# A change to a kernel

A Trainium2 kernel in Tile. Each change is traced through the code before it is run; then its result is given, and at the end why.

## The inputs

From the reference program:

~~~python
kernel_name = 'mk_cond_seq_d4_seqx_r4_2796f5'
~~~

The reference program's inputs, by name, type and shape:

~~~text
x: float32 [4, 512, 288]
cond_1152: float32 [4, 288]
L0_cond_w_adaln: float32 [288, 1728]
L0_cond_b_adaln: float32 [1728]
L0_cond_w_qkv: float32 [288, 864]
L0_cond_b_qkv: float32 [864]
L0_cond_w_proj: float32 [288, 288]
L0_cond_b_proj: float32 [288]
L0_cond_w_gate: float32 [288, 4]
L0_cond_w1: float32 [4, 288, 1152]
L0_cond_b1: float32 [4, 1152]
L0_cond_w2: float32 [4, 1152, 288]
L0_cond_b2: float32 [4, 288]
L1_cond_W_qkv: float32 [288, 864]
L1_cond_b_qkv: float32 [864]
L1_cond_W_proj: float32 [288, 288]
L1_cond_b_proj: float32 [288]
L1_cond_W_fc1: float32 [288, 1152]
L1_cond_b_fc1: float32 [1152]
L1_cond_W_fc2: float32 [1152, 288]
L1_cond_b_fc2: float32 [288]
L1_cond_W_ada: float32 [288, 1728]
L1_cond_b_ada: float32 [1728]
L2_cond_qkv_w: float32 [288, 864]
L2_cond_qkv_b: float32 [864]
L2_cond_proj_w: float32 [288, 288]
L2_cond_proj_b: float32 [288]
L2_cond_fc1_w: float32 [288, 1152]
L2_cond_fc1_b: float32 [1152]
L2_cond_fc2_w: float32 [1152, 288]
L2_cond_fc2_b: float32 [288]
L2_cond_ada_w: float32 [288, 1728]
L2_cond_ada_b: float32 [1728]
L3_cond_qkv_w: float32 [288, 864]
L3_cond_qkv_b: float32 [864]
L3_cond_out_w: float32 [288, 288]
L3_cond_out_b: float32 [288]
L3_cond_w1: float32 [288, 1152]
L3_cond_b1: float32 [1152]
L3_cond_w2: float32 [1152, 288]
L3_cond_b2: float32 [288]
L3_cond_ada_w: float32 [288, 1728]
L3_cond_ada_b: float32 [1728]
~~~

## The kernel

This version passes the check below. Parts that the changes do not touch are left out, as marked.

~~~python
from contextlib import ExitStack
import numpy as np
import concourse.bass as bass
import concourse.tile as tile
from concourse import mybir
from concourse._compat import with_exitstack
from concourse.masks import make_identity
F32 = mybir.dt.float32
AF = mybir.ActivationFunctionType
ALU = mybir.AluOpType
AX = mybir.AxisListType
B, S, C = 4, 512, 288
NH, HD = 16, 18
NE = 4
FF = 4 * C
P = 128
KP = 96
NK = C // KP
HP = 32
HG = P // HP
NG = NH // HG
NT = B * S // P
TB = S // P
# ... lines 24 to 26 left out
ONE = HD
SCALE = HD**-0.5
# ... lines 29 to 32 left out
CX = KF * P + NR * RC
HO = HD + 1
UQ = 2 * HG * HO
NQ = NG * UQ
NQB = -(-NQ // P)
LEAD = 6
N_UNITS = B * NG
N_STEPS = N_UNITS * TB
ATT_GAPS = 2 * (LEAD + N_STEPS + 1)
MLP_GAPS = 2 * NF
BT = 2 * P
N_BLOCKS = 2 * B * S // BT + NE - 1
# ... lines 45 to 52 left out
def tile_dit_blocks(ctx: ExitStack, tc: tile.TileContext, x_in, cond_t, sel_den, sel_b, w_gate, layers, out):
    nc = tc.nc
    const = ctx.enter_context(tc.tile_pool(name="const", bufs=1))
    wpool = ctx.enter_context(tc.tile_pool(name="wpool", bufs=1))
    work = ctx.enter_context(tc.tile_pool(name="work", bufs=2))
    small = ctx.enter_context(tc.tile_pool(name="small", bufs=2))
    psum = ctx.enter_context(tc.tile_pool(name="psum", bufs=1, space=bass.MemoryType.PSUM))
    dram = ctx.enter_context(tc.tile_pool(name="dram", bufs=2, space=bass.MemoryType.DRAM))
    ctx.enter_context(tc.manual_schedule())
    banks = psum.tile([P, 8, 512], F32, name="banks")
    n_layers = len(layers)
    flow = {"now": 0, "turn": 0, "others": (6, 7), "credit": 0.0, "rate": 0.0}
    chain, beside = [], []
    ready = {}
    products, lanes, loads, spreads, casts, moves = [], [], [], [], [], []
    open_product, open_lane, open_load, open_spread, open_cast, open_move = [], [], [], [], [], []
    WAIT = "wait"
# ... lines 70 to 72 left out
    def mark(key, delay=1):
        ready[key] = flow["now"] + delay
    def other():
        flow["turn"] += 1
        free = flow["others"]
        return banks[:, free[flow["turn"] % len(free)], :]
    def task(where, due, reads, gen):
        where.append((due, reads, gen))
        where.sort(key=lambda item: item[0])
    def take(where, late_only, slack=0):
        for i, (due, reads, gen) in enumerate(where):
# ... lines 84 to 113 left out
        before = flow["turn"]
# ... lines 115 to 140 left out
    def follow(used):
        flow["credit"] = min(flow["credit"] + flow["rate"], 3.0)
        bank = [not used]
        def piece(item):
            if item[1]:
                if not bank[0]:
                    return False
                bank[0] = item[1] = False
            cost = next(item[0], None)
            if cost is None:
                (chain if item in chain else beside).remove(item)
# ... lines 152 to 155 left out
            if cost is WAIT:
# ... lines 157 to 159 left out
        for item in beside + chain:
            if item[1]:
                piece(item)
        for item in list(beside):
# ... lines 164 to 167 left out
        for item in list(chain):
            while flow["credit"] > 0 and piece(item):
                pass
    def rebase(start):
        for key in ready:
            ready[key] += start - flow["now"]
        flow["now"] = start
    def close():
        us = 0.0
        while open_product:
# ... lines 178 to 181 left out
            if took is WAIT:
# ... lines 183 to 190 left out
                open_product.pop()
    silu_c = const.tile([P, KF + 1, B], F32, name="silu_c")
    nc.sync.dma_start(silu_c[:, :KF, :], cond_t[: KF * P, :].rearrange("(k p) b -> p k b", p=P))
    nc.sync.dma_start(silu_c[:RC, KF, :], cond_t[KF * P :, :])
    x = const.tile([P, NT, C], F32, name="x")
    wg = const.tile([P, KF + 1, NE], F32, name="wg")
    ident = const.tile([P, P], F32, name="ident")
    make_identity(nc, ident)
    ones = const.tile([P, P], F32, name="ones")
# ... lines 200 to 210 stand in the diff
    nc.scalar.activation(silu_c[:RC, KF], silu_c[:RC, KF], AF.Silu)
    w_att = {l: {} for l in range(n_layers)}
    def load_attention(l):
        w, t = layers[l], w_att[l]
        wqk = wpool.tile([P, NK, NQ + C], F32, tag="wqk", name=f"wqk{l}")
        if l == OVER_HEADS:
            wqk = t["wqkv"] = wqk[:, :, : 3 * C]
            nc.sync.dma_start(wqk[:KP], w["wqkv"].rearrange("(k p) f -> p k f", p=KP))
            nc.sync.dma_start(wqk[KP : KP + 1, NK - 1, :], w["bqkv"])
        else:
            src = w["wqk"].rearrange("(k p) s (h d) -> p k s h d", p=KP, d=HP)
            bias = w["bqk"].rearrange("(o j d) s g -> o s g j d", o=1, d=HP)
            t["wqk"] = wqk[:, :, :NQ]
            wv = t["wv"] = wqk[:, :, NQ:]
            def load_unit(g, queue):
                for s in range(2):
                    at = slice(g * UQ + s * HG * HO, g * UQ + (s + 1) * HG * HO)
                    for k in range(NK):
                        queue.dma_start(
                            wqk[:KP, k, at].rearrange("p (j d) -> p j d", d=HO),
                            src[:, k, s, g * HG : (g + 1) * HG, :HO],
                        )
                    queue.dma_start(
                        wqk[KP : KP + 1, NK - 1, at].rearrange("p (j d) -> p j d", d=HO), bias[:, s, g, :, :HO]
                    )
                mark(("loaded", l, g), 6)
            def load_values():
                nc.sync.dma_start(wv[:KP], w["wv"].rearrange("(k p) f -> p k f", p=KP))
                nc.sync.dma_start(wv[KP : KP + 1, NK - 1, :], w["bv"])
            def load_whole(n):
                whole = work.tile([P, NK * S], F32, tag="hm", bufs=4, name="whole").rearrange(
                    "p (g k s f) -> p g k s f", g=n, k=NK, s=2
                )
                rows = w["wqk"].rearrange("(k p) s (g f) -> p k s g f", p=KP, f=P)
                for g in range(n):
                    for s in range(2):
                        nc.sync.dma_start(whole[:KP, g, :, s, :], rows[:, :, s, g, :])
                        nc.sync.dma_start(
                            whole[KP : KP + 1, g, NK - 1, s, :], w["bqk"][:, s, g : g + 1].rearrange("p o -> o p")
                        )
                return whole
            t["load unit"], t["load values"], t["load whole"] = load_unit, load_values, load_whole
            if l > 0:
                for g in range(NG):
# ... lines 255 to 257 left out
                    if l == OVER_HEADS + 1 and g < NG - 1:
                        for _ in range(5):
                            yield WAIT
        mark(("loaded", l), 6)
        yield 0.0
    def load_projection(l):
        w, t = layers[l], w_att[l]
        wp = wpool.tile([P, NG, C], F32, tag="wp", name=f"wp{l}")
        t["wp"] = wp
        if l == OVER_HEADS:
            nc.sync.dma_start(wp[:KP, :NK, :], w["wp"].rearrange("(k p) f -> p k f", p=KP))
            nc.sync.dma_start(wp[KP : KP + 1, NK - 1, :], w["bp"])
        else:
# ... lines 271 to 283 stand in the diff
        rows = src.rearrange("o r (i j c) -> j r (o i) c", i=3, j=3)
        for j in range(3):
            nc.sync.dma_start(rest[j * RC : (j + 1) * RC], rows[j])
        return rest
    def load_mlp(l, e):
        w = layers[l]
        f = 3 * P
        t = w_mlp[l, e] = {"w1": [], "w2": []}
        for i in range(NF // 3):
            full = wpool.tile([P, KF, f], F32, tag="w1", bufs=4, name=f"w1_{l}_{e}_{i}")
            cols = slice(i * f, (i + 1) * f)
# ... lines 295 to 297 left out
            t["w1"].append((full, rest[:, i, :]))
            w2 = wpool.tile([P, 3, C], F32, tag="w2", bufs=4, name=f"w2_{l}_{e}_{i}")
            nc.sync.dma_start(w2, w["w2"][e, cols, :].rearrange("(n p) c -> p n c", p=P))
            t["w2"].append(w2)
            if i == 1:
# ... lines 303 to 305 left out
                nc.sync.dma_start(t["b2"], w["b2"][e : e + 1, :].to_broadcast([P, C]))
            yield 0.0
    mods, gates, gate_rows, rows_of, w_mod = {}, {}, {}, {}, {}
    def load_modulation(l, half, kinds, tag):
        w = layers[l]
        for kind in kinds:
            wa = w_mod[l, half, kind] = (wpool if tag == "w2" else work).tile(
# ... lines 313 to 316 left out
            at = slice((3 * half + kind) * C, (3 * half + kind + 1) * C)
            nc.sync.dma_start(wa[:, :KF, :], w["wada"][: KF * P, at].rearrange("(k p) f -> p k f", p=P))
            nc.sync.dma_start(wa[:RC, KF, :], w["wada"][KF * P :, at])
            nc.sync.dma_start(
                w_mod[l, half][kind * HP : kind * HP + B, :], w["bada"][:, at].partition_broadcast(B)
            )
            mark(("ada", l, half, kind), 6)
            yield WAIT
    def mod_product(l, half, kinds):
# ... lines 326 to 330 left out
        for k in range(KF + 1):
            rows = slice(0, P if k < KF else RC)
            for kind in kinds:
                nc.tensor.matmul(
                    pr[kind * HP : kind * HP + B, :C], silu_c[rows, k, :],
                    w_mod[l, half, kind][rows, k, :], start=k == 0, stop=k == KF,
                )
        for kind in kinds:
            at = slice(kind * HP, kind * HP + B)
# ... lines 340 to 349 left out
    def modulation(l, half, kinds=range(3)):
        mod_product(l, half, kinds)
        if (l, half) == (0, 1):
            scale = rows_of[l, half][HP : HP + B, :C]
# ... lines 354 to 385 left out
    def gating(l, half):
        gate = gates[l, half] = wpool.tile([P, B, C], F32, tag=f"gate{half}", name=f"gate_{l}_{half}")
        nc.sync.dma_start(
            gate.rearrange("p b c -> p (b c)"),
            gate_rows[l, half].rearrange("(o b) c -> o (b c)", o=1).to_broadcast([P, B * C]),
        )
        mark(("gate", l, half), 8)
        yield 0.0
    tokens_mod = {}
    def token_modulation(b):
        tokens_mod[b] = [work.tile([P, C], F32, tag="ho", bufs=2, name=f"mod_{k}_{b}") for k in range(2)]
        for kind in range(2):
            nc.sync.dma_start(tokens_mod[b][kind], tokens_mod["rows"][kind][b : b + 1, :].to_broadcast([P, C]))
        mark(("token mod", b), 8)
        yield 0.0
    xh, ht = {}, {}
    held = []
    def norm(l, half, b):
        key = (l, half, b)
# ... lines 405 to 413 left out
        if scalar:
# ... lines 415 to 417 left out
            nc.gpsimd.tensor_tensor(off, mv[:, :, 0], rstd, ALU.mult)
            nc.gpsimd.tensor_scalar_mul(off, off, -1.0)
            for _ in range(3):
                yield WAIT
# ... lines 422 to 424 left out
        while held:
            yield WAIT
        held.append(key)
        xh[key] = work.tile([P, TB, CX], F32, tag="xh", bufs=1, name=f"xh_{n}")
        yield 0.0 if scalar else 0.6
        for t in range(TB):
            to = xh[key][:, t, :C]
            if scalar:
                nc.scalar.activation(
                    to, x[:, b * TB + t, :], AF.Identity, bias=off[:, t : t + 1], scale=rstd[:, t : t + 1]
                )
            elif (l, half) == (0, 1):
                add, scale = tokens_mod[b]
                nc.vector.scalar_tensor_tensor(
                    to, x[:, b * TB + t, :], mv[:, t, 0:1], scale, ALU.subtract, ALU.mult
                )
                nc.vector.scalar_tensor_tensor(to, to, rstd[:, t : t + 1], add, ALU.mult, ALU.add)
            else:
                nc.vector.tensor_scalar(
                    to, x[:, b * TB + t, :], mv[:, t, 0:1], rstd[:, t : t + 1], ALU.subtract, ALU.mult
# ... lines 445 to 459 stand in the diff
        key = (l, half, b)
        mod = mods[l, half]
        if half == 0:
            ht[key] = work.tile([P, NK, S], F32, tag="ht", bufs=2, name=f"ht_{l}_{half}_{b}")
        else:
            ht[key] = work.tile([P, NK, S], F32, tag="hm", bufs=4, name=f"ht_{l}_{half}_{b}")
        for k in range(NK):
            if half == 0:
                at, n = k * KP, KP + (1 if k == NK - 1 else 0)
# ... lines 469 to 471 left out
            for t in range(TB):
                nc.tensor.transpose(to[:n, t * P : (t + 1) * P], xh[key][:, t, at : at + n], ident)
            nc.scalar.activation(
                ht[key][:n, k, :], to[:n, :], AF.Identity, bias=mod[:n, 0, k, b : b + 1],
                scale=mod[:n, 1, k, b : b + 1],
            )
            if k == NK - 1:
                held.remove(key)
                mark(("ht",) + key)
            yield Whole(0.43)
    def add_gated(t0, n, pp, gate, name, bias=None):
        b = t0 // TB
        upd = work.tile([P, 2, C], F32, tag="upd", bufs=2, name=f"upd_{name}")
        if bias is not None:
            nc.vector.tensor_tensor(upd[:, :n, :], pp, bias.unsqueeze(1).to_broadcast([P, n, C]), ALU.add)
            pp = upd[:, :n, :]
        nc.vector.tensor_tensor(upd[:, :n, :], pp, gate[:, b : b + 1, :].to_broadcast([P, n, C]), ALU.mult)
        nc.gpsimd.tensor_tensor(x[:, t0 : t0 + n, :], x[:, t0 : t0 + n, :], upd[:, :n, :], ALU.add)
    def heads(va):
        return va[:, :, : NH * HO].rearrange("p t (h d) -> p t h d", d=HO)
    def attention(l, start):
        w = w_att[l]
        PACE = (0.3, 1.0)
        qk, sums, done, ex, rec = {}, {}, {}, {}, {}
        SUMS = banks[:, 5, :]
# ... lines 497 to 502 left out
        def constants():
            va = work.tile([P, TB, NH * HO + HP - HO], F32, tag="va", bufs=1, name=f"va_{l}")
            vas.append(va)
            nc.gpsimd.memset(va, 0.0)
            nc.gpsimd.memset(heads(va)[:, :, :, ONE : ONE + 1], 1.0)
            mark(("va", l))
            yield 0.5
        def count(b):
            counts[b] += 1
            if counts[b] == TB + NQB + (2 if b < len(direct) // 2 else 0):
                mark(("first products", l, b))
        def product(to, st, mv, us):
            for k in range(NK):
                rows = slice(0, KP + (1 if k == NK - 1 else 0))
                nc.tensor.matmul(to, st(rows, k), mv(rows, k), start=k == 0, stop=k == NK - 1)
                if k < NK - 1:
                    yield us
        def values(b, t):
            pv = other()[:, :C]
            h = ht[l, 0, b]
            yield from product(
                pv, lambda r, k: h[r, k, t * P : (t + 1) * P], lambda r, k: w["wv"][r, k, :], 0.48
            )
            nc.vector.tensor_copy(heads(vas[0])[:, t, :, :HD], pv.rearrange("p (h d) -> p h d", d=HD))
            mark(("values", l, b, t), 0)
            count(b)
            yield 0.48
        packed = {}
        def queries_keys(b, m):
            h = ht[l, 0, b]
            n = min(P, NQ - m * P)
            pq = other()
            yield from product(
                pq[:n, :], lambda r, k: w["wqk"][r, k, m * P : m * P + n], lambda r, k: h[r, k, :], 0.86
            )
            t = packed[b, m] = work.tile([P, S], F32, tag="qc", bufs=3, name=f"qc_{l}_{b}_{m}")
            nc.scalar.copy(t[:n, :], pq[:n, :])
            mark(("packed", l, b, m), int(l + b > 0))
            count(b)
            yield 0.86
        def straight(u):
            h, t = ht[l, 0, 0], spreads_of[u]
            qk[u] = t
# ... lines 546 to 552 stand in the diff
                    if u == direct[-1]:
                        warm = small.tile([P, 1], F32, tag="warm", bufs=1, name=f"warm_{l}")
                        nc.scalar.activation(warm, ident[:, :1], AF.Exp)
                yield Whole(0.86)
        def spread(u):
            b, g = divmod(u, NG)
            t = qk[u] = spreads_of[u % 4]
            for j in range(HG):
                for s in range(2):
                    at = g * UQ + (s * HG + j) * HO
                    end = at + HO
                    to = j * HP
                    while at < end:
                        m, r = divmod(at, P)
                        n = min(end - at, P - r)
                        queue = nc.scalar if u == 0 and j >= HG // 2 else nc.sync
# ... lines 569 to 572 left out
                mark(("all spread", l), 8)
            yield 0.0
        def score(to, u, c, of, j):
            r = slice(j * HP, (j + 1) * HP)
            nc.tensor.matmul(to, qk[u][r, of, c * P : (c + 1) * P], qk[u][r, 1 - of, :], start=True, stop=True)
        def maxima(step, bank, runs):
            u, c = divmod(step + LEAD, TB)
            assert ("spread", l, u) in ready
            for j in range(HG):
# ... lines 582 to 588 stand in the diff
        def ahead(step, c):
            u = (step + LEAD) // TB
            for j in range(0, HG, 2):
                pair = [other() for _ in range(2)]
# ... lines 593 to 599 stand in the diff
        def weights(step, to, runs):
            u, c = divmod(step, TB)
            assert ("set", l, u) in ready
            for j in range(HG):
                score(banks[:, to[j], :], u, c, 1, j)
            for i in range(2):
                ex[step, i] = work.tile([P, 2, S], F32, tag="ex", bufs=6, name=f"ex_{l}_{step}_{i}")
# ... lines 607 to 625 stand in the diff
            u, c = divmod(step, TB)
            b, g = divmod(u, NG)
            assert ("values", l, b, c) in ready
            for j in range(HG):
                at = (g * HG + j) * HO
                nc.tensor.matmul(
                    to[j * HP : (j + 1) * HP, :], vas[0][:, c, at : at + HP], ex[step, j // 2][:, j % 2, :],
                    start=first, stop=last,
                )
            if g == NG - 1:
                mark(("values free", l, b, c), 0)
            if not last:
                return
            if u not in done:
                done[u] = work.tile([P, S], F32, tag="ot", bufs=7, name=f"ot_{l}_{u}")
                nc.scalar.copy(done[u], to)
# ... lines 642 to 645 left out
        def denominators(u):
            pd = other()
            for c in range(TB):
                nc.tensor.transpose(pd[:, c * P : (c + 1) * P], done[u][:, c * P : (c + 1) * P], ident)
            r1 = small.tile([P, TB, HG, 1], F32, tag="r1", name=f"r1_{l}_{u}")
            nc.vector.reciprocal(
                r1, pd.rearrange("p (c j d) -> p c j d", c=TB, j=HG)[:, :, :, ONE : ONE + 1]
            )
            rec[u] = work.tile([P, TB, HG, HP], F32, tag="rows", bufs=1, name=f"rec_{l}_{u}")
            nc.gpsimd.tensor_copy(rec[u], r1.to_broadcast([P, TB, HG, HP]))
            mark(("reciprocals", l, u), 2)
            yield 0.5
        def normalise(u):
            pd = other()
            for c in range(TB):
                nc.tensor.transpose(
                    pd[:, c * P : (c + 1) * P], rec[u][:, c].rearrange("p j d -> p (j d)"), ident
                )
            nc.vector.tensor_tensor(done[u], pd, done[u], ALU.mult)
            mark(("outputs", l, u))
            yield 0.5
        def project(b, t):
            pp = other()[:, :C]
            for g in range(NG):
                nc.tensor.matmul(
                    pp, done[b * NG + g][:, t * P : (t + 1) * P], w["wp"][:, g, :], start=g == 0, stop=g == NG - 1
                )
                if g < NG - 1:
                    yield 0.48
            add_gated(b * TB + t, 1, pp.unsqueeze(1), gates[l, 0], f"a_{l}_{b}_{t}")
# ... lines 676 to 678 left out
        def steps(inside=None, tail=None):
            end = N_STEPS - LEAD
# ... lines 681 to 689 left out
            for step in range(first_step, N_STEPS + 1):
                odd = step % 2
                mark(("step", l, step), 0)
                if step < end:
# ... lines 694 to 698 left out
                elif step < end:
                    if odd:
                        maxima(step, 4, (1, 1, 2))
                        weights(step, (0, 1, 2, 3), (2, 2))
                        whole_products(1.7)
                    else:
                        weights(step, (0, 1, 2, 3), (1, 1, 2))
# ... lines 706 to 715 left out
                else:
                    if step == end:
# ... lines 718 to 720 left out
                    if step < N_STEPS:
                        weights(step, (3, 4, 0, 1), (2, 2))
                    if step == end:
                        sum_pair(step - 1, SUMS)
                    else:
                        c = (step - 1) % TB
                        sum_values(step - 1, SUMS, c == 0 or step - 1 == end, c == TB - 1)
# ... lines 728 to 730 left out
        def ring_of(b, m):
            m, b = (m - 3, b) if m >= 3 else (m - 3 + NQB, b - 1)
            if b < 0:
                return None
            return b * NG + min(NG - 1, ((m + 1) * P - 1) // UQ)
        prev = l - 1
        idle = [] if l == 0 else [("over heads", prev)] if prev == OVER_HEADS else [("values free", prev, B - 1, TB - 1)]
        early = start - 80 if hidden else at_step(-LEAD) - 20
        task(lanes, early, idle, constants())
        if l > 0:
# ... lines 741 to 748 stand in the diff
                task(products, start - 24 + 3 * (step + LEAD), [("spread", l, u)], ahead(step, c))
        for b in range(B):
            s0 = b * NG * TB
            last = s0 + NG * TB
            first = hidden and b == 0
            task(
                lanes, start - 70 if first else at_step(s0 - LEAD - 9 if b else s0 - LEAD - 6),
                [("x", l, 0, b)] + ([("scattered", B - 1)] if l == 1 else []) + ([("step", l, 0)] if b else []),
                norm(l, 0, b),
            )
            free = [("first products", l, b - 2)] if b >= 2 else []
            if prev == OVER_HEADS and b < 2:
                free = [[("first products", prev, B - 1), ("x", prev, 1, B - 2)], [("x", prev, 1, B - 1), ("first products", l, 0)]][b]
            task(
                products, start - 60 if first else at_step(s0 - 12 if b else s0 - LEAD - 4),
                [("xh", l, 0, b), ("mod", l, 0)] + free, chunks(l, 0, b),
            )
            for t in range(TB):
                free = ("va", l) if b == 0 else ("values free", l, b - 1, t)
                at = s0 + (-1, -1, 1, 1)[t]
# ... lines 769 to 775 stand in the diff
                task(
                    products, at_step(last if b + 1 == B else at),
                    [("outputs", l, b * NG + g) for g in range(NG)] + [("gate", l, 0), ("projection", l)] + hold,
                    project(b, t),
                )
            for u in direct if b == 0 else ():
                task(
                    products, at_step(-LEAD - 2 + 4 * u),
                    [("ht", l, 0, 0), ("whole", l, u)] + ([("step", l, -LEAD)] if u else []), straight(u),
                )
            for m in range(2 if b == 0 and direct else 0, NQB):
                free = [("spread", l, ring_of(b, m))] if ring_of(b, m) is not None else idle
                at = s0 + (((-10, -9, -5, -1, 3) if l else (0, 0, -4, -3, 3)) if b == 0 else (-11, -9, -7, -5, -3))[m]
                hold = [("step", l, at)] if at >= 0 or l == 0 else []
# ... lines 790 to 796 stand in the diff
                u, s = b * NG + g, s0 + g * TB
                free = [("qk free", l, u - 4)] if u >= 4 else idle
                blocks = range(g * UQ // P, -(-(g + 1) * UQ // P))
                if u not in direct:
                    task(
                        spreads, start - (42, 32)[u] if hidden and u < 2 else at_step(s - LEAD - 2),
                        [("packed", l, b, m) for m in blocks] + free + ["cleared"] + ([("set", l, 0)] if direct and u == 2 else []),
                        spread(u),
                    )
                due = start - 9 if hidden and u == 0 else at_step(s + 1 - LEAD + TB - 2) + 1
                task(products, due, [("maxima", l, u)], set_maxima(u))
                task(products, at_step(s + TB + 1), [("sums", l, u)], denominators(u))
                task(products, at_step(s + TB + 2), [("reciprocals", l, u)], normalise(u))
        return steps
    def attention_over_heads(l):
        w = w_att[l]
        GH = 4
        QUERIES = [banks[:, 6, :], banks[:, 5, :]]
        qkv, sc, pv, o, scratch, rt = {}, {}, {}, {}, {}, {}
        tiles = [(b, t) for b in range(B) for t in range(TB)]
        def kept(i, s):
            b, t = tiles[i]
            h = ht[l, 0, b]
            to = QUERIES[i % 2][:, :C] if s == 0 else other()[:, :C]
            for k in range(NK):
                n = KP + (1 if k == NK - 1 else 0)
                nc.tensor.matmul(
                    to, h[:n, k, t * P : (t + 1) * P], w["wqkv"][:n, k, s * C : (s + 1) * C],
                    start=k == 0, stop=k == NK - 1,
# ... lines 826 to 830 left out
            if s:
                nc.scalar.activation(
                    qkv[i][:, s - 1].rearrange("p h d -> p (h d)"), to, AF.Copy, scale=SCALE if s == 1 else 1.0
                )
        def weigh(i, g):
            hs = slice(g * GH, (g + 1) * GH)
            if g == 0:
                sc[i] = work.tile([P, NH, NH], F32, tag="hs", bufs=4, name=f"hs_{l}_{i}")
            prod = work.tile([P, GH, NH, HD], F32, tag="va", bufs=1, name=f"pq_{l}_{i}_{g}")
            nc.vector.tensor_tensor(
                prod,
                QUERIES[i % 2][:, :C].rearrange("p (h d) -> p h d", d=HD)[:, hs, :].unsqueeze(2).to_broadcast([P, GH, NH, HD]),
                qkv[i][:, 0].unsqueeze(1).to_broadcast([P, GH, NH, HD]),
                ALU.mult,
            )
            nc.vector.tensor_reduce(sc[i][:, hs, :], prod, AX.X, ALU.add)
# ... lines 847 to 853 stand in the diff
            engine = nc.vector if i >= len(tiles) - 2 and g % 2 else nc.gpsimd
            engine.tensor_tensor(
                prod,
                sc[i][:, hs, :].unsqueeze(2).to_broadcast([P, GH, HD, NH]),
                qkv[i][:, 1].rearrange("p h d -> p d h").unsqueeze(1).to_broadcast([P, GH, HD, NH]),
                ALU.mult,
            )
            pv[i, g] = prod
        def summed(i, g):
            hs = slice(g * GH, (g + 1) * GH)
            if g == 0:
                o[i] = work.tile([P, NH, HD], F32, tag="ho", bufs=2, name=f"ho_{l}_{i}")
            nc.vector.tensor_reduce(o[i][:, hs, :], pv.pop((i, g)), AX.X, ALU.add)
        def denominators(i):
            den = o["den", i] = small.tile([P, NH, 1], F32, tag="hd1", name=f"hd1_{l}_{i}")
            nc.vector.tensor_reduce(den, sc[i], AX.X, ALU.add)
            nc.vector.reciprocal(den, den)
        def finish(i):
            b, t = tiles[i]
            if t == 0:
                scratch[b] = dram.tile([NH, S, HD], F32, tag="scratch", name=f"scratch_{l}_{b}")
            den = o.pop(("den", i))
            engine = nc.vector if i == len(tiles) - 1 else nc.gpsimd
            engine.tensor_tensor(o[i], o[i], den.to_broadcast([P, NH, HD]), ALU.mult)
            nc.sync.dma_start(scratch[b][:, t * P : (t + 1) * P, :].rearrange("h t d -> t h d"), o[i])
        def read(b):
            rows = work.tile([P, TB, C + 1], F32, tag="rows", bufs=1, name=f"rows_{l}_{b}")
# ... lines 881 to 885 left out
            xh["rows", b] = rows
        def turned(b, k):
            if k == 0:
                rt[b] = work.tile([P, NK, S], F32, tag="ht", bufs=2, name=f"rt_{l}_{b}")
            n = KP + (1 if k == NK - 1 else 0)
            to = other()
            for t in range(TB):
                nc.tensor.transpose(to[:n, t * P : (t + 1) * P], xh["rows", b][:, t, k * KP : k * KP + n], ident)
# ... lines 894 to 908 stand in the diff
        def turn_normed(half, b):
            yield from until(("mod", l, half), ("xh", l, half, b))
            turn = chunks(l, half, b)
            for k in range(NK):
                yield BANK
                next(turn)
                yield -0.9
        def before(b):
            yield from until(("x", l, 0, b))
            if b >= 2:
                yield from until(("first products", l, b - 2))
# ... lines 920 to 931 stand in the diff
                yield -0.9
            for t in range(TB):
# ... lines 934 to 940 stand in the diff
        def stream():
            n = len(tiles)
            yield from until(("loaded", l), ("ht", l, 0, 0))
            for s in (1, 2, 0):
                if s:
                    yield BANK
# ... lines 947 to 952 stand in the diff
            def second(behind=2):
                k = at["weighted"]
                cost = 0.0
                if k < 4 * at["weighed"]:
                    if k % 4 == 0:
                        denominators(k // 4)
                        cost += 0.7
                    weighted(k // 4, k % 4)
                    at["weighted"] += 1
                k = at["summed"]
                if k < at["weighted"] - behind:
                    summed(k // 4, k % 4)
                    at["summed"] += 1
                    cost += 1.4
                    if k % 4 == 3:
                        finish(k // 4)
                        if k // 4 % TB == TB - 1:
# ... lines 970 to 978 stand in the diff
                left = [1, 2, 0] if i + 1 < n else []
                come = ("ht", l, 0, (i + 1) // TB)
                def next_kept():
                    s = left.pop(0)
                    if s:
                        yield BANK
                    kept(i + 1, s)
                    yield -1.5
                for g in range(4):
                    weigh(i, g)
# ... lines 989 to 995 stand in the diff
                shift(i)
                if i % TB == TB - 2:
                    mark(("first products", l, i // TB), 1)
                at["shifted"] = i + 1
                yield 0.4
                if i % TB == 0 and 2 <= i // TB + 1 < B:
                    beside.append([before(i // TB + 1), False])
                while left:
                    if ready.get(come, 1 << 30) <= flow["now"]:
                        yield from next_kept()
                    elif waiting():
                        second()
                        yield 3.2
                    elif at["weighed"] + 2 <= at["shifted"]:
                        for _ in range(4):
                            yield WAIT
                        exps()
                    elif at["summed"] < at["weighted"]:
                        yield second(0)
# ... lines 1015 to 1029 stand in the diff
    HALF = B // 2 - 1
    DONE = [min(max(4 * b + 4 + NE - 1, EARLY + NE) + len(SHORT), N_BLOCKS) for b in range(B)]
    def tiles_of(i):
        return 1 if i in SHORT else 2
    lg = const.tile([P, NT, NE], F32, name="lg")
    chosen = const.tile([P, 2, NT, NE], F32, name="chosen")
    shares = const.tile([P, 2, NT], F32, name="shares")
    places = const.tile([P, 2, NT], mybir.dt.int32, name="places")
    tick = const.tile([P, 1], F32, name="tick")
    arenas, arena_at, arena_used = [], {}, [0, 0]
    lower = const.tile([P, NE, NE], F32, name="lower")
    steps_of = const.tile([P, 8], F32, name="steps_of")
    count_up = const.tile([P, N_BLOCKS], F32, name="count_up")
    firsts = const.tile([P, N_BLOCKS], F32, name="firsts")
    seen, opened, beyond, tail = (const.tile([P, NE], F32, name=n) for n in ("seen", "opened", "beyond", "tail"))
    n_open = const.tile([P, 1], F32, name="n_open")
    expert_of = const.tile([P, N_BLOCKS], F32, name="expert_of")
    early = const.tile([P, N_BLOCKS], F32, name="early")
    lists = [const.tile([1, N_BLOCKS], mybir.dt.int32, name=f"list{i}") for i in range(2)]
# ... lines 1049 to 1075 left out
        for t, step in ((steps_of, BT), (count_up, 1), (firsts, BT)):
# ... lines 1077 to 1084 left out
        zeros = work.tile([P, NK * S], F32, tag="hm", bufs=4, name="zeros")[:, :S]
# ... lines 1086 to 1094 left out
    def logits(b):
        key = (0, 1, b)
        h = work.tile([P, NK, S], F32, tag="hm", bufs=4, name=f"hl_{b}")
# ... lines 1098 to 1110 left out
        lt = work.tile([P, S], F32, tag="qm", bufs=1, name=f"lt_{b}")[:NE, :]
# ... lines 1112 to 1119 left out
    def tiny(shape, tag):
        n = int(np.prod(shape))
        if tag not in arena_at:
            n = max(n, NE * N_BLOCKS) if tag.startswith("taken") else n
            if arena_used[0] + n > arena_used[1]:
                arenas.append(
                    work.tile([P, NH, NH], F32, tag="hs", bufs=4, name=f"arena{len(arenas)}").rearrange("p a b -> p (a b)")
# ... lines 1127 to 1140 left out
        more, same = tiny(shape[1:], "taken"), tiny(shape[1:], "taken2")
# ... lines 1142 to 1173 left out
    def place(b):
# ... lines 1175 to 1179 left out
        total, new, first, end = (tiny([NE], n) for n in ("total", "new", "first", "end"))
# ... lines 1181 to 1197 left out
        at, open_at = tiny([TB, NE], "at"), tiny([TB, NE], "open_at")
# ... lines 1199 to 1204 left out
        sel, of = tiny([2, TB, NE], "sel"), tiny([2, TB], "of")
# ... lines 1206 to 1242 left out
    def scatter(b):
        key = (0, 1, b)
# ... lines 1245 to 1256 left out
    def share(b):
        l = lg[:, b * TB : (b + 1) * TB, :]
        both = blocks.pop(("both", b))
        top = tiny([TB, 1], "top")
# ... lines 1261 to 1278 left out
    def listing(last):
        V = nc.vector
        one = slice(0, 1)
        N = N_BLOCKS
# ... lines 1283 to 1285 left out
        def square(name):
            return work.tile([P, 2, C], F32, tag="upd", bufs=2, name=f"{name}_{last}")[one].rearrange(
# ... lines 1288 to 1295 left out
        def last_blocks(to, op, fill):
            room = tiny([NE, N], "taken")[one]
# ... lines 1298 to 1357 left out
    def load_block(i):
# ... lines 1359 to 1365 left out
        room = work.tile([P, NK, S], F32, tag="hm", bufs=4, name=f"block_{i}").rearrange("p k s -> p (k s)")
# ... lines 1367 to 1405 left out
        to = other()
# ... lines 1407 to 1411 left out
        to = other()
# ... lines 1413 to 1417 left out
    def expert_block(i):
# ... lines 1419 to 1422 left out
        def wait_for(key):
# ... lines 1424 to 1479 left out
    def gather(b):
        for h in range(2):
            room = work.tile([P, NK, S], F32, tag="hm", bufs=4, name=f"outs_{b}_{h}").rearrange("p k s -> p (k s)")
# ... lines 1483 to 1511 left out
    def experts(base, start):
        task(lanes, base + 6, [], expert_constants())
        task(loads, base + 10, [("maxima", 0, 1)], clear_memory())
        for b in range(B):
            due = base + 2 * (LEAD + (b + 1) * NG * TB + 14)
# ... lines 1517 to 1527 left out
            end = start + DONE[b] * MLP_GAPS
# ... lines 1529 to 1553 left out
    def mlp(l, e, b, groups, hook=None, home="ot"):
        h, w, gate = ht[l, 1, b], w_mlp[l, e], gates[l, 1]
        func = AF.Gelu if l == 2 else AF.Gelu_apprx_tanh
        US = 0.5
        def up(fs):
# ... lines 1559 to 1570 left out
            if home == "hm":
                room = work.tile([P, NK, S], F32, tag="hm", bufs=4, name=f"hid_{l}_{e}_{b}_{fs[0]}")
# ... lines 1573 to 1606 left out
    def half_mlp(l, b, half, hook=None):
        h, w, gate = ht[l, 1, b], w_mlp[l, 0], gates[l, 1]
# ... lines 1609 to 1647 left out
                y = work.tile([P, 2, C], F32, tag="upd", bufs=2, name=f"upd_m_{l}_{b}_{half}")
# ... lines 1649 to 1679 left out
    for g in (2, 1, 3, 0):
        w_att[0]["load unit"](g, nc.sync)
    list(load_modulation(0, 0, range(2, 3), "w2"))
    def load_later():
        load_tokens(1)
        yield WAIT
        nc.sync.dma_start(wg[:, :KF, :], w_gate[: KF * P, :].rearrange("(k p) e -> p k e", p=P))
        nc.sync.dma_start(wg[:RC, KF, :], w_gate[KF * P :, :])
        for b in range(2, B):
            for _ in range(8):
                yield WAIT
# ... lines 1691 to 1693 left out
    for l in range(n_layers):
# ... lines 1695 to 1701 left out
        if l == 0:
            task(products, -100, [("xh", 0, 0, 0)], modulation(l, 0, range(2)))
            task(loads, base, [("spread", l, 2)], load_projection(l))
            task(products, base + 14, [("mod", l, 0), ("ada", 0, 0, 2), ("step", 0, 1)], gate_product(l, 0))
            halves = [(m // 2, m % 2) for m in range(1, 2 * n_layers)]
            for i, half in enumerate(halves):
                free = [("step", 0, 7 * i + 1)] + ([("modulated",) + halves[i - 1]] if i else [])
                at = base + 2 * (LEAD + 7 * i) + 2
                task(casts, at, free, load_modulation(*half, range(3), "w2"))
                task(products, at + 10, [("ada",) + half + (2,), ("gate row", 0, 0)], modulation(*half))
        before = [("x", l - 1, 1, B - 1)] if l else []
        task(casts, base + 20, [("gate row", l, 0)] + before + ([("step", 0, 6)] if l == 0 else []), gating(l, 0))
        before = [("x", l, 0, B - 1)] if l else []
        task(casts, base + 60, [("gate row", l, 1)] + (before if l else [("step", 0, 4)]), gating(l, 1))
        if l == OVER_HEADS:
            due = starts["attention", l - 1] + 2 * (N_STEPS - 14)
            task(lanes, due, [("x", l, 0, 0), ("early MLP", 0)], norm(l, 0, 0))
            task(products, due + 6, [("xh", l, 0, 0), ("mod", l, 0), ("first products", l - 1, B - 2)], chunks(l, 0, 0))
            task(loads, base - 40, [("first products", l - 1, B - 1), ("all spread", l - 1)], load_attention(l))
# ... lines 1721 to 1725 left out
        for b in range(B):
            due = base + 2 * ((b + 1) * NG * TB + 24)
            later = []
            if l == OVER_HEADS - 1:
                if b <= len(INSIDE):
                    due = base + 2 * ((b + 1) * NG * TB + 12)
                if b:
                    later = [("early MLP", min(b, len(INSIDE)) - 1)]
            task(lanes, due, [("x", l, 1, b)] + later, norm(l, 1, b))
# ... lines 1735 to 1741 stand in the diff
    for _ in range(12):
        gap(1.0)
    def lead_attention(l, **more):
        rebase(starts["attention", l])
        steps[l](**more)
        assert flow["now"] == starts["mlp", l]
        flow["others"] = (7,)
    def flush(l):
        while pending_down:
# ... lines 1751 to 1753 left out
    def loader(l, e):
        tiles = load_mlp(l, e)
        next(tiles)
        return lambda i: next(tiles, None)
# ... lines 1758 to 1762 left out
    def early_mlp(b):
        assert ready[("ht", 1, 1, b)] <= flow["now"]
        mlp(1, 0, b, TRIOS, home="hm")
        while pending_down:
            pending_down.pop()()
        mark(("early MLP", b), 0)
    def begin_chain():
        flow["others"] = (2, 7)
        flow["rate"] = 1.0
        chain.append([attention_over_heads(OVER_HEADS), False])
# ... lines 1773 to 1775 left out
    for b in range(len(INSIDE), B):
        while ready.get(("ht", 1, 1, b), 1 << 30) > flow["now"]:
# ... lines 1778 to 1781 left out
    for b in range(B):
        while any(ready.get(key, 1 << 30) > flow["now"] for key in (("ht", 2, 1, b), ("gate", 2, 1))):
# ... lines 1784 to 1788 left out
    assert not chain and not beside
# ... lines 1790 to 1793 left out
    assert not products and not lanes and not loads and not spreads
# ... lines 1795 to 1800 left out
def _lay_out(inputs):
# ... lines 1802 to 1819 left out
    for l in range(NL):
# ... lines 1821 to 1838 left out
        wqk = np.zeros((C, 2, NH, HP), np.float32)
# ... lines 1840 to 1843 left out
        wp = np.zeros((NH, HP, C), np.float32)
# ... lines 1845 to 1875 left out
~~~

## The check

Each version is built for the chip and then run in the instruction-level simulator with its race detector on. The run must end, and the outputs must be finite and agree with the reference within bounds. A version can fail by a data race, a semaphore race, a deadlock, NaN or inf, wrong values, a read of memory that it has not written, or a refusal by the build. The simulator fills memory that was never written with NaN and refuses most reads of bytes that still belong to an earlier tile. Tile gives a tile its slot at its first write; tiles of one tag take their slots in the order in which the code first writes them, while other ready work may be reordered; a deadlock over slots is found when the kernel is built.

## Change 1, to the kernel above

~~~diff
--- before.py
+++ after.py
@@ -200,11 +200,11 @@
     nc.gpsimd.memset(ones, 1.0)
     minus_half = const.tile([P, TB], F32, name="minus_half")
     nc.gpsimd.memset(minus_half, -0.5)
-    mxs = [const.tile([P, TB, HG], F32, name=f"mx{i}") for i in range(2)]
+    mxs = [const.tile([P, HG, TB], F32, name=f"mx{i}") for i in range(2)]
     spreads_of = [const.tile([P, 2, S], F32, name=f"qk{i}") for i in range(4)]
-    def clear():
+    def clear(engine):
         for t in spreads_of:
-            nc.gpsimd.memset(t, 0.0)
+            engine.memset(t, 0.0)
         mark("cleared")
         yield 0.5
     nc.scalar.activation(silu_c[:, :KF], silu_c[:, :KF], AF.Silu)
@@ -271,13 +271,6 @@
             nc.sync.dma_start(wp, w["wp"].rearrange("(g p) f -> p g f", p=P))
         mark(("projection", l), 6)
         yield 0.0
-    def scale_queries(l, g):
-        at = slice(g * UQ, g * UQ + HG * HO)
-        for k in range(NK):
-            q = w_att[l]["wqk"][: KP + (1 if k == NK - 1 else 0), k, at]
-            nc.gpsimd.tensor_scalar_mul(q, q, SCALE)
-        mark(("weights", l, g), 1 if l == 0 else 5)
-        yield 0.2
     w_mlp = {}
     def load_rest(src, name):
         rest = wpool.tile([P, 3, P], F32, tag="w1r", bufs=2, name=f"w1r_{name}")
@@ -445,15 +438,16 @@
                 )
             if t < TB - 1:
                 yield 0.1 if scalar else 0.6
+        copy = nc.scalar.copy if scalar else nc.gpsimd.tensor_copy
         if (l, half) == (0, 1):
             pass
         elif half == 1:
-            nc.gpsimd.tensor_copy(
+            copy(
                 xh[key][:, :, C:].rearrange("p t (r c) -> p t r c", c=RC),
                 xh[key][:, :, KF * P : C].unsqueeze(2).to_broadcast([P, TB, NR - 1, RC]),
             )
         else:
-            nc.gpsimd.memset(xh[key][:, :, C : C + 1], 1.0)
+            copy(xh[key][:, :, C : C + 1], ones[:, :TB].unsqueeze(2))
         mark(("xh",) + key, 4 if scalar else 3)
         yield 0.1 if scalar else 0.6
     def chunks(l, half, b):
@@ -546,7 +540,7 @@
             for s in range(2):
                 pq = other()
                 yield from product(pq, lambda r, k: wholes[0][r, u, k, s, :], lambda r, k: h[r, k, :], 0.86)
-                nc.scalar.activation(t[:, s, :], pq, AF.Copy, scale=1.0 if s else SCALE)
+                nc.scalar.activation(t[:, s, :], pq, AF.Copy)
                 count(0)
                 if s:
                     mark(("spread", l, u), 1)
@@ -582,7 +576,7 @@
                 score(banks[:, bank + j, :], u, c, 0, j)
             j = 0
             for n in runs:
-                nc.vector.tensor_reduce(mxs[u % 2][:, c, j : j + n], banks[:, bank + j : bank + j + n, :], AX.X, ALU.max)
+                nc.vector.tensor_reduce(mxs[u % 2][:, j : j + n, c], banks[:, bank + j : bank + j + n, :], AX.X, ALU.max)
                 j += n
             if c == TB - 1:
                 mark(("maxima", l, u), 0 if step >= 0 else 3)
@@ -593,7 +587,7 @@
                 for i in range(2):
                     score(pair[i], u, c, 0, j + i)
                 for i in range(2):
-                    nc.vector.tensor_reduce(mxs[u % 2][:, c, j + i : j + i + 1], pair[i], AX.X, ALU.max)
+                    nc.vector.tensor_reduce(mxs[u % 2][:, j + i, c : c + 1], pair[i], AX.X, ALU.max)
                 if j == HG - 2 and c == TB - 1:
                     mark(("maxima", l, u), 4)
                 yield Whole(1.3)
@@ -607,19 +601,21 @@
             j = 0
             for n in runs:
                 nc.scalar.activation(
-                    ex[step, j // 2][:, j % 2 : j % 2 + n, :], banks[:, to[j] : to[j] + n, :], AF.Exp
+                    ex[step, j // 2][:, j % 2 : j % 2 + n, :], banks[:, to[j] : to[j] + n, :], AF.Exp, scale=SCALE
                 )
                 j += n
             if c == TB - 1:
                 mark(("qk free", l, u), 0)
         def set_maxima(u):
             pm = other()
-            for c in range(TB):
-                nc.tensor.transpose(pm[:HG, c * P : (c + 1) * P], mxs[u % 2][:, c], ident)
-            t = work.tile([P, S], F32, tag="qm", bufs=1, name=f"maxima_{l}_{u}")
-            nc.scalar.copy(t[:HG, :], pm[:HG, :])
-            for j in range(HG):
-                nc.sync.dma_start(qk[u][j * HP + ONE : j * HP + ONE + 1, 0, :], t[j : j + 1, :])
+            n = HG * TB
+            nc.tensor.transpose(pm[:n, :P], mxs[u % 2].rearrange("p j c -> p (j c)"), ident)
+            t = work.tile([P, S], F32, tag="qm", bufs=1, name=f"maxima_{l}_{u}")[:n, :P]
+            nc.scalar.copy(t, pm[:n, :P])
+            nc.sync.dma_start(
+                qk[u].rearrange("(j r) s f -> r s j f", r=HP)[ONE, 0].rearrange("j (c f) -> j c f", c=TB),
+                t,
+            )
             mark(("set", l, u), 0)
             yield 0.5
         def sum_values(step, to, first, last):
@@ -741,8 +737,6 @@
             spread_all = [] if prev == OVER_HEADS else [("all spread", prev)]
             task(loads, early, [("first products", prev, B - 1)] + spread_all, load_attention(l))
             task(loads, early, [("x", prev, 1, B - 1)], load_projection(l))
-        for g in range(NG):
-            task(lanes, early, [("loaded", l, g)] + ([] if l else [("xh", 0, 0, 0)]), scale_queries(l, g))
         if hidden:
             for step in range(-LEAD, 0):
                 u, c = divmod(step + LEAD, TB)
@@ -769,7 +763,7 @@
                 hold = [("step", l, at)] if at >= 0 else [] if l else [("step", l, -2)]
                 task(
                     products, start - 30 if at < first_step else at_step(at),
-                    [("ht", l, 0, b), ("weights", l, 0), free] + hold, values(b, t)
+                    [("ht", l, 0, b), ("loaded", l, 0), free] + hold, values(b, t)
                 )
                 at = last + (3, 4, 6, 8)[t] if b + 2 < B else last + (3, 5, 7, 9)[t]
                 hold = [("step", l, at)] if b + 1 < B else []
@@ -790,7 +784,7 @@
                 due = start - (50, 48, 34, 20)[m] if hidden and at < 0 else at_step(at)
                 units = range(m * P // UQ, min(NG, -(-(m + 1) * P // UQ)))
                 task(
-                    products, due, [("ht", l, 0, b)] + [("weights", l, g) for g in units] + free + hold,
+                    products, due, [("ht", l, 0, b)] + [("loaded", l, g) for g in units] + free + hold,
                     queries_keys(b, m),
                 )
             for g in range(NG):
@@ -847,7 +841,8 @@
         def shift(i):
             top = small.tile([P, NH, 1], F32, tag="ht1", name=f"ht1_{l}_{i}")
             nc.vector.tensor_reduce(top, sc[i], AX.X, ALU.max)
-            nc.gpsimd.tensor_tensor(sc[i], sc[i], top.to_broadcast([P, NH, NH]), ALU.subtract)
+            engine = nc.vector if i == len(tiles) - 1 else nc.gpsimd
+            engine.tensor_tensor(sc[i], sc[i], top.to_broadcast([P, NH, NH]), ALU.subtract)
         def weighted(i, g):
             hs = slice(g * GH, (g + 1) * GH)
             prod = work.tile([P, GH, HD, NH], F32, tag="ex", bufs=6, name=f"pv_{l}_{i}_{g}")
@@ -894,15 +889,23 @@
             nc.scalar.copy(rt[b][:n, k, :], to[:n, :])
         def project(b, t):
             pp = other()[:, :C]
+            to = x[:, b * TB + t, :]
             for k in range(NK):
                 n = KP + (1 if k == NK - 1 else 0)
                 nc.tensor.matmul(
-                    pp, rt[b][:n, k, t * P : (t + 1) * P], w["wp"][:n, k, :], start=k == 0, stop=k == NK - 1
-                )
-            upd = work.tile([P, 2, C], F32, tag="upd", bufs=2, name=f"upd_a_{l}_{b}_{t}")
-            nc.scalar.copy(upd[:, 0, :], pp)
-            nc.gpsimd.tensor_tensor(upd[:, 0, :], upd[:, 0, :], gates[l, 0][:, b, :], ALU.mult)
-            nc.gpsimd.tensor_tensor(x[:, b * TB + t, :], x[:, b * TB + t, :], upd[:, 0, :], ALU.add)
+                    pp, rt[b][:n, k, t * P : (t + 1) * P], gated[k][:n, :C], start=k == 0, stop=False
+                )
+            nc.tensor.matmul(pp, ident, to, start=False, stop=True)
+            nc.scalar.copy(to, pp)
+        gated = [None] * NK
+        def gate_projection(b):
+            yield from until(("gate", l, 0), ("projection", l))
+            for k in range(NK):
+                n = KP + (1 if k == NK - 1 else 0)
+                gated[k] = work.tile([P, S], F32, tag="qc", bufs=3, name=f"wp_{l}_{b}_{k}")
+                nc.gpsimd.tensor_tensor(gated[k][:n, :C], w["wp"][:n, k, :], gates[l, 0][:n, b, :], ALU.mult)
+                yield 0.1
+            mark(("gated", b))
         def until(*keys):
             while any(ready.get(key, 1 << 30) > flow["now"] for key in keys):
                 yield WAIT
@@ -920,12 +923,12 @@
             yield from norm(l, 0, b)
             yield from turn_normed(0, b)
         def after(b):
-            for _ in range(3):
+            for _ in range(3 if b < B - 1 else 1):
                 yield WAIT
             read(b)
-            for _ in range(6):
+            for _ in range(6 if b < B - 1 else 3):
                 yield WAIT
-            yield from until(("gate", l, 0), ("projection", l))
+            yield from until(("gated", b))
             for k in range(NK):
                 yield BANK
                 turned(b, k)
@@ -934,7 +937,9 @@
                 yield BANK
                 project(b, t)
                 yield -1.5
-            mark(("x", l, 1, b), 4)
+            mark(("x", l, 1, b), 2)
+            if b < B - 1:
+                beside.append([gate_projection(b + 1), False])
             yield from until(("x", l, 1, b))
             yield from norm(l, 1, b)
             yield from turn_normed(1, b)
@@ -947,6 +952,7 @@
                 kept(0, s)
                 yield -1.5
             beside.append([before(1), False])
+            beside.append([gate_projection(0), False])
             yield from until(("values free", l - 1, B - 1, TB - 1))
             del ready["cleared"]
             at = {"shifted": 0, "weighed": 0, "weighted": 0, "summed": 0}
@@ -970,9 +976,10 @@
                             beside.append([after(k // 4 // TB), False])
                 return cost
             def exps():
-                for j in range(at["weighed"], at["weighed"] + 2):
+                end = min(at["weighed"] + 2, at["shifted"])
+                for j in range(at["weighed"], end):
                     nc.scalar.activation(sc[j], sc[j], AF.Exp)
-                at["weighed"] += 2
+                at["weighed"] = end
             def waiting():
                 return at["weighted"] < 4 * at["weighed"]
             for i in range(n):
@@ -989,7 +996,7 @@
                     yield 2.8
                     if g > 0 and left and ready.get(come, 1 << 30) <= flow["now"]:
                         yield from next_kept()
-                    if g == 1 and i % 2 == 0 and at["weighed"] < i:
+                    if g == 1 and (i % 2 == 0 or i == n - 1) and at["weighed"] < i:
                         exps()
                     if waiting():
                         yield second()
@@ -1015,15 +1022,13 @@
                     else:
                         yield WAIT
             while at["summed"] < 4 * n:
-                if not waiting() and at["weighed"] < n:
-                    yield WAIT
-                    yield WAIT
+                if at["weighed"] < n:
                     exps()
                 second(2 if waiting() else 0)
                 yield 2.8
             mark(("over heads", l))
             flow["others"] = (4, 5, 6, 7)
-            yield from clear()
+            yield from clear(nc.vector)
         return stream()
     SP = mybir.EngineType.SP
     ROWS = N_BLOCKS * BT
@@ -1735,7 +1740,7 @@
             task(products, due + 4, [("xh", l, 1, b), ("mod", l, 1)], chunks(l, 1, b))
         task(loads, base, [("mlp", l - 1)], load_mlp(l, 0))
     flow["now"] = -1
-    list(clear())
+    list(clear(nc.gpsimd))
     while ready.get(("ht", 0, 0, 0), 1 << 30) > flow["now"]:
         gap(0.5)
     rebase(starts["attention", 0] - 12)
~~~

### Trace

1. Hunks in order.
- a. `mxs` goes from [P, TB, HG] to [P, HG, TB]; `clear` takes an engine.
- b. `scale_queries` and its mark ("weights", l, g) are removed.
- c. `norm`: the tail of `xh` is written by a copy (ScalarE or GpSimd); the ones column is copied from `ones`.
- d. `straight` drops the scale.
- e. `maxima` and `ahead` write `mxs` with swapped indices.
- f. Exp takes `scale=SCALE`; `set_maxima` uses one transpose, one copy into tag "qm", one DMA into `qk[u]`.
- g. The `scale_queries` tasks go; `values` and `queries_keys` wait on ("loaded", l, g).
- h. `shift`: the subtract of the last tile moves to VectorE.
- i. Over-heads `project` uses `gated[k]` (tag "qc", bufs=3) and an identity matmul of `x`; `gate_projection` is new.
- j. `after`: shorter waits, ("gated", b), launch of `gate_projection(b + 1)`.
- k. `exps` is bounded by `at["shifted"]`; `clear(nc.vector)` in the stream, `clear(nc.gpsimd)` at the start.

2. Scale (b, d, f). Before, the queries were scaled, so the maxima placed in row ONE were of scaled scores and Exp saw s·SCALE − max. Now queries and maxima are both unscaled, and Exp computes exp(SCALE·(s − max)), the same value. Did `scale_queries` also cover the extra column? Its slice spans `HG * HO` = 76 columns, including each head's column 18 on the query side. That row of `qk[u]` is overwritten by `set_maxima`, and `straight` changes consistently. The over-heads path keeps its own scale in `kept`. No scale is lost or doubled.

3. Removed waits (g). ("weights", l, g) followed ("loaded", l, g), which `load_unit` marks. For l = 0, the new readers still need ("ht", l, 0, b), which follows ("xh", 0, 0, 0). The marks only steer trace order, and the DMA write of `wqk` precedes the mark, so Tile sees write before read. `values` reads `wv`; where `load values` is called is left out. Traces move about five ticks earlier for l > 0.

4. `norm` (c). `ones[:, :TB].unsqueeze(2)` is [128, 4, 1], matching `xh[key][:, :, C : C + 1]`. `ones` is set by `nc.gpsimd.memset(ones, 1.0)` at the top. Both operands are SBUF, legal for either engine. The half == 1 copy reads columns 256..287 and writes from 288, which are disjoint.

5. Maxima layout (e). With runs (1, 1, 2): outputs `[:, 0:1, c]`, `[:, 1:2, c]`, `[:, 2:4, c]`, shapes [128, n] with step 4, from inputs [128, n, 512]. In `ahead`, `[:, j + i, c : c + 1]` is [128, 1]. Over c = 0..3 and j = 0..3 all 16 columns are written before ("maxima", l, u).

6. `set_maxima`, source side. n = 16. The transpose gives `pm[:16, :128]` with row j·4 + c holding head j, token block c. The copy writes `t` = [16, 128], exactly what the DMA reads. The element order (j, c, f) agrees with the destination's order, so the values intended are the old ones.

7. `set_maxima`, destination side. `qk[u]` is [128, 2, 512], one partition row = 1024 elements. `"(j r) s f -> r s j f"` with r = 32 gives steps r: 1024 (one partition), s: 512, j: 32768 (32 partitions), f: 1. Indexing `[ONE, 0]` starts at partition 18 and removes r and s. What remains is [[32768, 4], [128, 4], [1, 128]]: partitions 18, 50, 82, 114.
Does a later dim step partitions? The Trainium skill, DMA: Bandwidth & Descriptors, warns that an SBUF-side pattern whose non-leading dim steps whole partitions mis-addresses, because the partition comes from dim 0 only. The intermediate view has that shape, but the final pattern does not: j is dim 0, and c and f stay within 512 elements of the row. Each element is named once.
Is a 32-partition step in dim 0 legal? The Trainium skill, SBUF — State Buffer, demands a step of exactly one row for compute engines and refers DMA to the rule above, which asks only that partitions come from dim 0. The two sides have different shapes, [4, 4, 128] against [16, 128], with 2048 elements each and equal 128-element runs. Whether the builder accepts integer indexing of the leading dim of an SBUF view and unequal shapes, the Trainium skill does not say.

8. Gated projection, values (i). Old: x += gate·(rt·wp). New: `gated[k]` = wp[:n, k]·gate[:n, b]; `gating` broadcasts the gate to all 128 partitions, so each row, the bias row 96 at k = 2 included, is scaled per column. `load_projection` wrote rows 0..95 and row 96 for k = 2, matching n = 96, 96, 97. The group starts with `start=k == 0`; `matmul(pp, ident, to, start=False, stop=True)` adds x onto the same 128 partitions × 288 columns, whose bits are set. All four matmuls are traced with no yield between them, so no other start hits the bank. `nc.scalar.copy(to, pp)` depends on `pp`, hence follows the read of `to`.

9. The shared list `gated`. `gate_projection(0)` starts in `stream`; `gate_projection(b + 1)` is appended only after the four `project(b, t)` are traced. `after(b + 1)` waits on ("gated", b + 1), marked after all three entries are replaced. No project reads another batch's tiles.

10. Slots of "qc". Three tiles per batch fill bufs=3. Batch b + 1's first writes wait for batch b's matmuls, all traced earlier. Could layer 1's `packed` tiles interleave? `gate_projection(0)` waits on ("gate", 2, 0), whose task requires ("x", 1, 1, B − 1), after all of layer 1's attention. Could layer 3's? `queries_keys` for b = 0, m < 3 has `ring_of` None and waits on `idle` = ("over heads", prev), marked once `at["summed"]` reaches 4n. At that moment `after(3)` has just been appended, and `gated` for batch 3 may hold all three slots. `queries_keys(0, m)` also needs ("ht", 3, 0, 0) and ("loaded", 3, g). A `packed` write traced before `turned(3, k)` would block ScalarE ahead of `nc.scalar.copy(rt…)`, a slot cycle. Against that, `assert not chain and not beside` stands after the layer-2 loops, and the due times (start − 50) come from `starts`, whose lines are left out. Layer 3's `wqk` (bufs=1) load conditions are also left out. The cycle is possible, not shown.

11. Does the gate arrive? The old `after` waited on the same two keys. ("x", 1, 1, 3) belongs to layer 1's attention and does not depend on this stream.

12. `exps` (k). n = 16. At i = 2, g = 1: weighed 0, shifted 2, tiles 0 and 1. At i = 14: tiles 12, 13. At i = 15: shifted 15, end = min(16, 15), tile 14 only. After `shift(15)`, the closing loop runs tile 15 once. Each tile gets one Exp, after its shift, and the "hs" slots free no later than before.

13. `shift` and `clear` (h, k). The VectorE subtract has two SBUF inputs, both at partition 0. `clear(nc.vector)` writes SBUF const tiles that Tile orders against their readers.

14. Weighing. No fault is certain from the printed lines. The riskiest new access is the single DMA in `set_maxima`; `[ONE, 0]` closes the addressing question by making j dim 0. A build refusal of that pattern ranks first among the remaining risks, the "qc" slot cycle of step 10 second. The forecast is a pass.

Verdict before the run: it passes the check (chance of passing: 64 in 100).

### Result

The version deadlocked.

~~~text
DeadlockException: Deadlock detected!
Tile qc_3_0_0_9567 (needed by I-9568, InstTensorCopy from kernel.py::533) is waiting for a slot of tag 'qc' of pool 'work' (bufs=3); all of that tag's slots are held by wp_2_3_0_9418, wp_2_3_1_9458, wp_2_3_2_9471.
If the tiles on a line above must be live at the same time, raise bufs= for their tag or give some of them another tag.
  line 1877, in kernel: with tile.TileContext(nc) as tc:
~~~

## Trying a fix

Step 10 found this cycle between layer 3's packed tiles and batch 3's gated weights. The message names `qc_3_0_0_9567`, needed by I-9568, and its three blockers: `wp_2_3_0_9418`, `wp_2_3_1_9458` and `wp_2_3_2_9471`, which fill tag "qc" until `project(3, t)`.

~~~diff
--- before.py
+++ after.py
@@ -903,5 +903,5 @@
             for k in range(NK):
                 n = KP + (1 if k == NK - 1 else 0)
-                gated[k] = work.tile([P, S], F32, tag="qc", bufs=3, name=f"wp_{l}_{b}_{k}")
+                gated[k] = work.tile([P, S], F32, tag="ex", bufs=6, name=f"wp_{l}_{b}_{k}")
                 nc.gpsimd.tensor_tensor(gated[k][:n, :C], w["wp"][:n, k, :], gates[l, 0][:n, b, :], ALU.mult)
                 yield 0.1
~~~

Tag "qc" is left to the packed tiles. In "ex", `second` keeps at most three products live during its write and the gated weights take three, exactly the six slots; layers 1 and 3 write their exponentials before and after that span. The tag's size already covers [P, S], so space does not grow. The main risk is a left-out MLP line that also uses "ex", or a second fault so far hidden. A pass is likely. Chance of passing: 80 in 100.

The patched version passed the check.

The run confirms that moving the gated weights to "ex" cures the build deadlock; the patched version was not run on a chip. It adds no wait of its own, but the gated weights now share six slots with the weighted products, which gives up spare slots. That no left-out MLP line uses "ex" remained a guess before the run, and that layer 3 writes its exponentials only after that span rests on left-out lines too. A key on layer 3's `queries_keys` after the last `project(3, t)` is another place to mend.

## Why change 1 failed

The rule that decides the case comes from the message: tiles of one tag that are live together cannot outnumber bufs, and here 3 + 1 > 3. A fourth tile alone would only wait for a slot. The wait cannot end when the fourth tile's first write is ordered ahead of work that the holders' last readers need, as step 10 describes for ScalarE. In the printed lines of the kernel before the change, "qc" held only `packed` tiles, guarded by `ring_of` and `idle`; neither guard follows the last reader of the gated weights.

On a chip. The build stops while the instructions are being ordered, so no program exists and nothing reaches a chip.

The trace in hindsight. Step 10 found the clash and left it: "The cycle is possible, not shown." Three points were not checked.

- "`wqk` (bufs=1) load conditions are also left out" is false. The diff prints `[("first products", prev, B - 1)] + spread_all`, with `spread_all` empty after the over-heads layer.
- ("ht", 3, 0, 0) was not followed. `chunks(3, 0, 0)` waits on `("x", prev, 1, B - 2)`, the mark after which `gate_projection(3)` is appended; only batch 1 waits on `B - 1`. The printed keys let the two overlap.
- `assert not chain and not beside` says only that both lists end empty; it orders no task from `products`.

The due times and the lines of `follow` that pace `after(3)` are left out, so the overlap was not certain from the printed lines. Still, no printed key excluded it.

Step 14 ranked the `set_maxima` DMA first. The patched version keeps it and passes the check.

To carry over. When a change puts new long-lived tiles under an existing pool tag, and they and the tag's other tiles could together exceed its bufs, list every other writer of that tag, the next layer's included. Where the slots do not suffice for both, look for what places each such write after the last readers of the tiles whose slots it needs; without that order, a slot deadlock at build is possible.
